# A change to a kernel

A Trainium2 kernel in raw Bass. Each change is traced through the code before it is run; then its result is given, and at the end why.

## The inputs

From the reference program:

~~~python
kernel_name = 'mk_conv_seq_d2_conv_nhwc256_r4_544317'
~~~

The reference program's inputs, by name, type and shape:

~~~text
x: float32 [4, 16, 16, 64]
L0_conv_gn_scale: float32 [64]
L0_conv_gn_bias: float32 [64]
L0_conv_w_qkv: float32 [64, 192]
L0_conv_w_out: float32 [64, 64]
L0_conv_b_out: float32 [64]
L1_conv_gamma: float32 [64]
L1_conv_beta: float32 [64]
L1_conv_Wq: float32 [64, 64]
L1_conv_bq: float32 [64]
L1_conv_Wk: float32 [64, 64]
L1_conv_bk: float32 [64]
L1_conv_Wv: float32 [64, 64]
L1_conv_bv: float32 [64]
L1_conv_Wp: float32 [64, 64]
L1_conv_bp: float32 [64]
~~~

## The kernel

This version passes the check below. Parts that the changes do not touch are left out, as marked.

~~~python
from contextlib import ExitStack
import numpy as np
import concourse.bass as bass
from concourse import mybir
F32 = mybir.dt.float32
F32R = mybir.dt.float32r
ALU = mybir.AluOpType
ACT = mybir.ActivationFunctionType
AX_X = mybir.AxisListType.X
B, N, C = 4, 256, 64
HALF = 128
HEADS = 4
HD = C // HEADS
PAIRS = HEADS // 2
GROUPS = 8
# ... lines 16 to 23 stand in the diff
def _place(*names_and_widths):
    for name, width in names_and_widths:
        _cols[name] = (_width[0], _width[0] + width)
        _width[0] += width
    return _width[0]
BN = 6
# ... lines 30 to 48 stand in the diff
    with ExitStack() as ctx:
        def sb(name, shape, dt=F32):
            return ctx.enter_context(nc.sbuf_tensor(name, shape, dt))
        def sem(name):
            return ctx.enter_context(nc.semaphore(name))
        par = sb("par", [128, WIDTH])
        def P(name):
            a, z = _cols[name]
            return par[:, a:z]
# ... lines 58 to 76 stand in the diff
        share_r = sb("share_r", [C, 128], F32R)
        idle = sb("idle", [128, 128], mybir.dt.bfloat16)
        eye = sb("eye", [128, 128])
        warm = sb("warm", [128, 1])
        half = sb("half", [C, B])
        bn = sb("bn", [C, 2, B, 6])
# ... lines 83 to 85 left out
        rstd = sb("rstd", [C, 2, B])
        sc = sb("sc", [C, 2, B])
# ... lines 88 to 95 stand in the diff
        ot = sb("ot", [128, B, N])
        rden = sb("rden", [128, B, 8])
        rn = sb("rn", [128, B, 8, 32])
        rt = sb("rt", [128, B, N])
        xn1 = sb("xn1", [C, B, N])
        xs1 = sb("xs1", [128, B, N], F32R)
        qs1 = sb("qs1", [128, B, N], F32R)
        kh1, kl1 = sb("kh1", [128, B, N], F32R), sb("kl1", [128, B, N], F32R)
        vn = sb("vn", [128, B, 2, 2, C + 1])
        nmax1 = sb("nmax1", [128, B, 2], F32R)
# ... lines 106 to 113 stand in the diff
        x_in = [sem(f"x_in{i}") for i in range(2)]
        a_in, b_in, c_in = sem("a_in"), sem("b_in"), sem("c_in")
        out_sent = sem("out_sent")
        const_ready = sem("const_ready")
# ... lines 118 to 124 stand in the diff
        var_ready, rstd_ready = sem("var_ready"), sem("rstd_ready")
# ... lines 126 to 133 stand in the diff
        pv_made, y_made = sem("pv_made"), sem("y_made")
        ot_ready, rden_ready, rn_ready, rt_ready = sem("ot_ready"), sem("rden_ready"), sem("rn_ready"), sem("rt_ready")
        xn1_ready, xhi1_ready, xs1_ready = sem("xn1_ready"), sem("xhi1_ready"), sem("xs1_ready")
        xs1_early = sem("xs1_early")
        q1_made, k1_made, vn_made = sem("q1_made"), sem("k1_made"), sem("vn_made")
        q1_hi, k1_hi, vn_ready = sem("q1_hi"), sem("k1_hi"), sem("vn_ready")
        q1_ready, k1_ready = sem("q1_ready"), sem("k1_ready")
        s1_made, s1_max = sem("s1_made"), sem("s1_max")
# ... lines 142 to 159 stand in the diff
            return slice(t * HALF, (t + 1) * HALF)
        def o1_tile(b, *half):
            tiles = 2 - len(half)
            return bank("PV1", b, *half)[:, 0, 0:tiles * (C + 1)].rearrange("p (t c) -> p t c", t=tiles)
        CHAINS = [(0, 0, 1), (0, 1, B)] + [(1, b, b + 1) for b in range(B)]
        CHAINS0 = len(CHAINS) - B
        def chain_of(layer, b):
            return next(i for i, (l, a, z) in enumerate(CHAINS) if l == layer and a <= b < z)
# ... lines 168 to 181 left out
        def _(pool):
# ... lines 183 to 192 left out
            nc.gpsimd.memset(half[:], -0.5).then_inc(const_ready, 1)
            nc.gpsimd.memset(share[:], 1 / 32).then_inc(const_ready, 1)
            nc.gpsimd.memset(v0[:], 1.0).then_inc(const_ready, 1)
# ... lines 196 to 248 stand in the diff
            act.dma_start(par[:, END_A:END_B], params[:, END_A:END_B]).then_inc(b_in, 16)
            act.wait_ge(idle_ready, 1)
# ... lines 251 to 264 stand in the diff
                act.wait_ge(c_in, 16)
                nc.scalar.copy(w1_h[:], wide1()).then_inc(w1_hi, 1)
# ... lines 267 to 274 stand in the diff
                nc.scalar.activation(xs0[0:C, 0, :], xin[:, 0, :], ACT.Identity,
                                     bias=tb[:, 0, 0:1], scale=sc[:, 0, 0:1]).then_inc(xhi_ready, 1)
            def x_norm(b):
                act.wait_ge(x_in[1], 16)
                act.wait_ge(sc_ready, chain_of(0, b) + 1)
                act.wait_ge(tb_ready, chain_of(0, b) + 1)
                nc.scalar.activation(xn0[:, b, :], xin[:, b, :], ACT.Identity,
                                     bias=tb[:, 0, b:b + 1], scale=sc[:, 0, b:b + 1]).then_inc(xn_ready, 1)
# ... lines 283 to 304 stand in the diff
                act.wait_ge(sc_ready, chain_of(1, b) + 1)
                act.wait_ge(tb_ready, chain_of(1, b) + 1)
                nc.scalar.activation(xn1[:, b, :], bank_y[0:C, 0:N], ACT.Identity,
                                     bias=tb[:, 1, b:b + 1], scale=sc[:, 1, b:b + 1]).then_inc(xn1_ready, 1)
            def x_hi1(b):
                act.wait_ge(xn1_ready, b + 1)
# ... lines 311 to 325 stand in the diff
                    nc.scalar.activation(pt1[:, b, :, token_tiles(half[0])], bank("T1", b, *half)[:, 0, :].rearrange("p (t n) -> p t n", t=2),
# ... lines 327 to 341 stand in the diff
            def then(ins):
                ins.then_inc(dve_step, 1)
                steps[0] += 1
                dve.wait_ge(dve_step, steps[0])
            def dve_then(ins):
                ins.then_inc(dve_step, 1)
# ... lines 348 to 369 stand in the diff
                for b in range(a, z):
                    ins = nc.vector.bn_aggr(mv[:, layer, b, :], hop_tile(i)[0:C, b - a].rearrange("p m s -> p (m s)"))
                ins.then_inc(var_ready, 1)
# ... lines 373 to 389 left out
            def x_norm(b):
                dve.wait_ge(tb_ready, 1)
                nc.vector.tensor_scalar(xn0[:, 0, :], xin[:, 0, :], sc[:, 0, 0:1], tb[:, 0, 0:1],
                                        ALU.mult, ALU.add).then_inc(xn_ready, 1)
            def x_lo(b):
                dve.wait_ge(xn_ready, 1)
                dve.wait_ge(xhi_ready, 1)
                nc.vector.tensor_tensor(xs0[C:128, 0, :], xn0[:, 0, :], xs0[0:C, 0, :].bitcast(F32),
# ... lines 398 to 421 stand in the diff
                dve.wait_ge(pv_made, b + 1)
                nc.vector.transpose(ot[:, b, :], bank_o[:, 0:N]).then_inc(ot_ready, 1)
            def out_denominator(b):
                dve.wait_ge(ot_ready, b + 1)
                nc.vector.reciprocal(rden[:, b, :], blocks(b)[:, :, HD]).then_inc(rden_ready, 1)
            def out_divided(b):
                dve.wait_ge(rden_ready, b + 1)
                dve.wait_ge(const_ready, 6)
                nc.vector.tensor_tensor(rn[:, b, :, 0:HD], blocks(b)[:, :, 0:HD],
                                        rden[:, b, :].unsqueeze(2).broadcast_to([128, 8, HD]), ALU.mult).then_inc(rn_ready, 1)
            def out_turned_back(b):
                dve.wait_ge(rn_ready, b + 1)
                nc.vector.transpose(rt[:, b, :], rn[:, b, :, :].rearrange("p k r -> p (k r)")).then_inc(rt_ready, 1)
            def blocks(b):
                return ot[:, b, :].rearrange("p (k r) -> p k r", r=32)
            def x_lo1(b):
                dve.wait_ge(xhi1_ready, b + 1)
                nc.vector.tensor_tensor(xs1[C:128, b, :], xn1[:, b, :], xs1[0:C, b, :].bitcast(F32),
# ... lines 440 to 450 stand in the diff
                if half:
                    nc.vector.tensor_reduce(nmax1[:, b, half[0]:half[0] + 1], bank("S1", b, *half)[:, 0, :], AX_X, ALU.max,
                                            negate=True).then_inc(s1_max, 1)
                else:
                    nc.vector.tensor_reduce(nmax1[:, b, :], bank("S1", b)[:, :, :], AX_X, ALU.max,
                                            negate=True).then_inc(s1_max, 1)
            def final(b, *half):
# ... lines 458 to 461 left out
                for i, t in enumerate(tiles):
                    ins = nc.vector.scalar_tensor_tensor(res[:, b, t, :], o1[:, i, 0:C], rden1[:, b, t:t + 1],
# ... lines 464 to 482 stand in the diff
                layer, a, z = CHAINS[i]
                pe.wait_ge(a_in, 16)
# ... lines 485 to 487 left out
                pe.wait_ge(const_ready, 1)
# ... lines 489 to 497 stand in the diff
                else:
                    pe.wait_ge(xs_ready, b)
            def x_split1(b):
                if b < LO1_POOL:
# ... lines 502 to 560 stand in the diff
                if b >= 1:
# ... lines 562 to 567 left out
            def y_input(b):
# ... lines 569 to 574 left out
                pe.matmul(bank_y[:, 0:N], wvn_h[:, 1:3, :].rearrange("p g c -> p (g c)"), xs0[:, b, :],
# ... lines 576 to 588 stand in the diff
                q_or_k1("Q1", b, 0, q1_made)
# ... lines 590 to 613 stand in the diff
                    mm = pe.matmul(o, q_t, kl1[:, b, :], start=False, stop=True)
# ... lines 615 to 621 stand in the diff
                    o, queries = o[:, 0, :].rearrange("p (t n) -> p t n", t=2), token_tiles(t)
                    pe.matmul(o, nmax1[:, b, t:t + 1].broadcast_to([128, 128]),
# ... lines 624 to 628 left out
                for j in range(2):
                    for part in (kh1, kl1):
                        mm = pe.matmul(o[:, j, :], part[:, b, token_tiles(j)], qs1[:, b, queries],
                                       start=False, stop=(j == 1 and part is kl1), skip_group_check=True)
                mm.then_inc(t1_made, 1)
# ... lines 634 to 640 stand in the diff
                        mm = pe.matmul(o1[:, i, :], pt1[:, b, j, token_tiles(t)], vn[:, b, j, 0, :],
                                       start=(j == 0), stop=(j == 1))
                mm.then_inc(pv1_made, 1)
            def keep_warm(times):
# ... lines 645 to 664 stand in the diff
    import concourse.bacc as bacc
    from concourse.bass_utils import run_bass_kernel_spmd
    params = np.zeros((128, WIDTH), np.float32)
    def put(name, value, rows=slice(0, 128)):
        a, z = _cols[name]
        params[rows, a:z] = value
    def twice(w):
        return np.concatenate([w, w], axis=0)
# ... lines 673 to 677 left out
    put("member", np.repeat(member, BN, axis=1), slice(0, C))
    for i, vec in ((V_SCALE0, L0_conv_gn_scale), (V_BIAS0, L0_conv_gn_bias),
# ... lines 680 to 694 stand in the diff
    put("p1", twice(np.asarray(L1_conv_Wp)))
    put("bp", np.asarray(L1_conv_bp)[None, :])
# ... lines 697 to 699 left out
    ins = [nc.dram_tensor(n, a.shape, mybir.dt.from_np(a.dtype), kind="ExternalInput").ap() for n, a in arrays.items()]
# ... lines 701 to 703 left out
~~~

## The check

Each version is built for the chip and then run in the instruction-level simulator with its race detector on. The run must end, and the outputs must be finite and agree with the reference within bounds. A version can fail by a data race, a semaphore race, a deadlock, NaN or inf, wrong values, a read of memory that it has not written, or a refusal by the build. The simulator fills memory that was never written with NaN and refuses most reads of bytes that still belong to an earlier tile.

## Change 1, to the kernel above

~~~diff
--- before.py
+++ after.py
@@ -16,8 +16,6 @@
 SCALE = float(C) ** -0.5
 EPS0, EPS1 = 1e-5, 1e-3
 HW = 32
-RING = 4
-PROJ = 2
 LO1_POOL = 3
 _cols = {}
 _width = [0]
@@ -30,19 +28,31 @@
 MEMBERS = C // GROUPS
 HOPW = MEMBERS * BN
 END_A = _place(("group", 128), ("vec", 16), ("member", HOPW))
-END_B = _place(("qkv0", 3 * C), ("ksub", 128))
-WIDTH = _place(("qk1", 2 * C), ("eye2", C), ("v1t", 2 * C), ("p1", C), ("bp", C), ("out0", C))
+END_B = _place(("qkv0", 3 * C))
+WIDTH = _place(("qk1", 2 * C), ("eye2", C), ("v1t", 2 * C), ("p1", C), ("bp", C), ("out0", 2 * C))
 V_SCALE0, V_BIAS0, V_SCALE1, V_BIAS1, V_BQ, V_BK, V_BV, V_QMASK = range(8)
 def _tiles(text):
     return tuple((name, *map(int, numbers)) for name, *numbers in (word.split(".") for word in text.split()))
-RING_TILES = _tiles("""
-    S.0.0 S.0.1 S.0.2 S.0.3 T.0.0 T.0.1 T.0.2 T.0.3 S.1.0 S.1.1 S.1.2 T.1.0 T.1.1 S.1.3
-    T.1.2 S.2.0 T.1.3 S.2.1 S.2.2 T.2.0 S.2.3 T.2.1 T.2.2 S.3.0 T.2.3 S.3.1 S.3.2 T.3.0 T.3.1 S.3.3
-    T.3.2 T.3.3 S1.0 S1.1 T1.0 T1.1 S1.2 PV1.0 PV1.1 T1.2 S1.3.0 S1.3.1 PV1.2 T1.3.0 T1.3.1 PV1.3.0
-    PV1.3.1""")
-PROJ_TILES = _tiles("""
-    K.0 Q.0 WV K.1 Q.1 V.0 Q.2 K.2 V.1 Q.3 K.3 V.2 V.3 Q1.0 K1.0 Q1.1 K1.1 VN.0 VN.1 Q1.2 K1.2 VN.2
-    Q1.3 K1.3 VN.3""")
+BANKS = tuple(map(_tiles, (
+    """
+        WV S.0.3 T.0.3 T.1.2 S.2.2 S.3.3 T.3.3 S1.0 Q1.2 Q1.3 T1.3.1
+    """,
+    """
+        QK.0 V.1 T.0.2 S.1.0 T.1.0 S.3.2 T.3.2 VN.0 VN.1 K1.2 PV1.1 S1.3.1
+    """,
+    """
+        V.0 QK.1 QK.3 S.2.1 T.2.1 S.3.1 Q1.0 T1.0 PV1.0 T1.2 PV1.3.0
+    """,
+    """
+        S.0.0 T.0.0 S.1.2 S.1.1 T.1.1 T.2.2 V.3 K1.0 S1.1 S1.2 S1.3.0 PV1.3.1
+    """,
+    """
+        S.0.1 T.0.1 V.2 T.1.3 T.2.0 S.3.0 T.3.0 K1.1 T1.1 VN.3 PV1.2
+    """,
+    """
+        S.0.2 QK.2 S.1.3 S.2.0 S.2.3 T.2.3 T.3.1 Q1.1 VN.2 K1.3 T1.3.0
+    """,
+)))
 def tokens(dram):
     return dram.rearrange("b h w c -> b (h w) c").rearrange("b (p t) c -> p b (t c)", t=2)
 def build(nc, x, params, out):
@@ -58,19 +68,18 @@
         def V(i, rows=C):
             a = _cols["vec"][0] + i
             return par[0:rows, a:a + 1]
-        def wide0(i):
-            return P("qkv0")[:, i * C:(i + 1) * C].rearrange("p (m h d) -> p m h d", m=PAIRS, h=2).unsqueeze(3).broadcast_to(
-                [128, PAIRS, 2, 4, HD])
+        def wide0():
+            return P("qkv0")[:, 0:2 * C].rearrange("p (i h d) -> p i h d", i=2, h=HEADS).unsqueeze(3).broadcast_to(
+                [128, 2, HEADS, 2, HD])
         def wide1():
             return P("qk1").rearrange("p (i c) -> p i c", i=2).unsqueeze(2).broadcast_to([128, 2, 2, C])
         xin = sb("xin", [C, B, N])
-        wqk_h, wqk_l = (sb(n, [128, 2, PAIRS, 2, 4, HD], F32R) for n in ("wqk_h", "wqk_l"))
+        wqk_h, wqk_l = (sb(n, [128, 2, HEADS, 2, HD], F32R) for n in ("wqk_h", "wqk_l"))
         wv0_h, wv0_l = sb("wv0_h", [128, C], F32R), sb("wv0_l", [128, C], F32R)
         w1_h, w1_l = sb("w1_h", [128, 2, 2, C], F32R), sb("w1_l", [128, 2, 2, C], F32R)
         wvn_h = sb("wvn_h", [128, 3, C], F32R)
         wvp_l = sb("wvp_l", [128, C], F32R)
         ident = sb("ident", [128, 128], F32R)
-        ksub = sb("ksub", [128, 128], F32R)
         row = sb("row", [C, C])
         row_s = sb("row_s", [C, C], F32R)
         share = sb("share", [C, 128])
@@ -88,8 +97,8 @@
         tb = sb("tb", [C, 2, B])
         xn0 = sb("xn0", [C, B, N])
         xs0 = sb("xs0", [128, B, N], F32R)
-        qs = sb("qs", [128, B, PAIRS, N], F32R)
-        ks = sb("ks", [128, B, PAIRS, N], F32R)
+        qk = sb("qk", [128, B, 2, N], F32R)
+        kl = sb("kl", [128, B, N], F32R)
         v0 = sb("v0", [128, B, 2, HEADS, HW])
         nmax = sb("nmax", [128, B, HEADS, 2], F32R)
         pt = sb("pt", [128, B, HEADS, 2, N])
@@ -106,8 +115,7 @@
         pt1 = sb("pt1", [128, B, 2, N])
         rden1 = sb("rden1", [128, B, 2])
         res = sb("res", [128, B, 2, C])
-        ring = [ctx.enter_context(nc.psum_tensor(f"ring{i}", [128, 2, N], F32)) for i in range(RING)]
-        proj = [ctx.enter_context(nc.psum_tensor(f"proj{i}", [128, 512], F32)) for i in range(PROJ)]
+        banks = [ctx.enter_context(nc.psum_tensor(f"bank{i}", [128, 2, N], F32)) for i in range(len(BANKS))]
         bank_y = ctx.enter_context(nc.psum_tensor("bank_y", [128, 512], F32))
         bank_o = ctx.enter_context(nc.psum_tensor("bank_o", [128, 512], F32))
         HOP = N
@@ -118,7 +126,7 @@
         spread_zero = sem("spread_zero")
         idle_ready, eye_zero, eye_ready = sem("idle_ready"), sem("eye_zero"), sem("eye_ready")
         split_consts = sem("split_consts")
-        w0_hi, wq_lo, wk_lo, wv_lo = sem("w0_hi"), sem("wq_lo"), sem("wk_lo"), sem("wv_lo")
+        w0_hi, w0_lo, wv_hi, wv_lo = sem("w0_hi"), sem("w0_lo"), sem("wv_hi"), sem("wv_lo")
         w1_hi, w1_lo = sem("w1_hi"), sem("w1_lo")
         wvp_made, wvp_hi, wvp_ready = sem("wvp_made"), sem("wvp_hi"), sem("wvp_ready")
         spread_ready, spread_hop, nmean_ready = sem("spread_ready"), sem("spread_hop"), sem("nmean_ready")
@@ -126,8 +134,8 @@
         sc_ready, tb_ready = sem("sc_ready"), sem("tb_ready")
         xn_ready, xhi_ready = sem("xn_ready"), sem("xhi_ready")
         xs_ready0, xs_ready = sem("xs_ready0"), sem("xs_ready")
-        q_made, k_made, k_less, v_made = sem("q_made"), sem("k_made"), sem("k_less"), sem("v_made")
-        q_hi, k_hi = sem("q_hi"), sem("k_hi")
+        qk_made, v_made = sem("qk_made"), sem("v_made")
+        qk_hi = sem("qk_hi")
         q_ready, k_ready, v_ready = sem("q_ready"), sem("k_ready"), sem("v_ready")
         s_made, s_max = sem("s_made"), sem("s_max")
         t_made, exp_done = sem("t_made"), sem("exp_done")
@@ -142,18 +150,20 @@
         t1_made, exp1_done, pv1_made = sem("t1_made"), sem("exp1_done"), sem("pv1_made")
         res_ready = sem("res_ready")
         dve_step = sem("dve_step")
-        read_by = {"S": s_max, "T": exp_done, "S1": s1_max, "T1": exp1_done,
-                   "WV": wvp_ready, "Q": q_ready, "K": k_ready, "V": v_ready, "Q1": q1_ready,
-                   "K1": k1_ready, "VN": vn_ready, "PV1": res_ready}
+        read_by = {"S": s_max, "T": exp_done, "S1": s1_max, "T1": exp1_done, "WV": wvp_ready, "QK": k_ready,
+                   "V": v_ready, "Q1": q1_ready, "K1": k1_ready, "VN": vn_ready, "PV1": res_ready}
+        def turn_of(b, h):
+            return HEADS * b + (h if b % 2 == 0 else (h + 2) % HEADS) + 1
         def bank(*tile):
-            if tile in RING_TILES:
-                return ring[RING_TILES.index(tile) % RING]
-            return proj[PROJ_TILES.index(tile) % PROJ]
-        def wait_bank(pe, tiles, *tile):
-            before = tiles.index(tile) - (RING if tiles is RING_TILES else PROJ)
-            if before >= 0:
-                name, image, part = (*tiles[before], 0, 0)[:3]
-                pe.wait_ge(read_by[name], (HEADS * image if name in ("S", "T") else image) + part + 1)
+            return next(bank for bank, tiles in zip(banks, BANKS) if tile in tiles)
+        def flat(*tile):
+            return bank(*tile).rearrange("p t n -> p (t n)")
+        def wait_bank(pe, *tile):
+            tiles = next(tiles for tiles in BANKS if tile in tiles)
+            at = tiles.index(tile)
+            if at > 0:
+                name, image, part = (*tiles[at - 1], 0, 0)[:3]
+                pe.wait_ge(read_by[name], turn_of(image, part) if name in ("S", "T") else image + part + 1)
         def nth(b, half=0):
             return b + half + 1
         def token_tiles(t):
@@ -196,53 +206,37 @@
             nc.gpsimd.memset(rn[:, :, :, HD:HD + 1], 1.0).then_inc(const_ready, 1)
             nc.gpsimd.memset(rn[:, :, :, HD + 1:32], 0.0).then_inc(const_ready, 1)
             nc.gpsimd.memset(vn[:], 1.0).then_inc(const_ready, 1)
+            last = []
+            def pool_wait():
+                if last:
+                    pool.wait_ge(*last[-1])
             def inverse_std(i):
                 layer, a, z = CHAINS[i]
                 pool.wait_ge(const_ready, 2)
+                pool_wait()
                 pool.wait_ge(var_ready, i + 1)
                 nc.gpsimd.tensor_tensor(rstd[:, layer, a:z], mv[:, layer, a:z, 1], half[:, a:z],
                                         ALU.pow).then_inc(rstd_ready, 1)
+                last.append((rstd_ready, i + 1))
             def x_lo(b):
+                pool_wait()
                 pool.wait_ge(xhi_ready, b + 1)
                 nc.gpsimd.tensor_tensor(xs0[C:128, b, :], xn0[:, b, :], xs0[0:C, b, :].bitcast(F32),
                                         ALU.subtract).then_inc(xs_ready, 1)
+                last.append((xs_ready, b))
             def x_lo1(b):
+                pool_wait()
                 pool.wait_ge(xhi1_ready, b + 1)
                 nc.gpsimd.tensor_tensor(xs1[C:128, b, :], xn1[:, b, :], xs1[0:C, b, :].bitcast(F32),
                                         ALU.subtract).then_inc(xs1_early, 1)
-            def weights_q_lo():
-                pool.wait_ge(w0_hi, 2)
-                nc.gpsimd.tensor_tensor(wqk_l[:, 0], wide0(0), wqk_h[:, 0].bitcast(F32), ALU.subtract).then_inc(wq_lo, 1)
+                last.append((xs1_early, b + 1))
             def weights1_lo():
+                pool_wait()
                 pool.wait_ge(w1_hi, 1)
                 nc.gpsimd.tensor_tensor(w1_l[:], wide1(), w1_h[:].bitcast(F32), ALU.subtract).then_inc(w1_lo, 1)
-            inverse_std(0)
-            pool.wait_ge(rstd_ready, 1)
-            weights_q_lo()
-            pool.wait_ge(wq_lo, 1)
-            inverse_std(1)
-            pool.wait_ge(rstd_ready, 2)
-            x_lo(1)
-            pool.wait_ge(xs_ready, 1)
-            x_lo(2)
-            pool.wait_ge(xs_ready, 2)
-            x_lo(3)
-            pool.wait_ge(xs_ready, 3)
-            weights1_lo()
-            pool.wait_ge(w1_lo, 1)
-            inverse_std(2)
-            pool.wait_ge(rstd_ready, 3)
-            x_lo1(0)
-            pool.wait_ge(xs1_early, 1)
-            inverse_std(3)
-            pool.wait_ge(rstd_ready, 4)
-            x_lo1(1)
-            pool.wait_ge(xs1_early, 2)
-            inverse_std(4)
-            pool.wait_ge(rstd_ready, 5)
-            x_lo1(2)
-            pool.wait_ge(xs1_early, 3)
-            inverse_std(5)
+                last.append((w1_lo, 1))
+            inverse_std(0); weights1_lo(); inverse_std(1); x_lo(1); x_lo(2); x_lo(3); inverse_std(2); x_lo1(0)
+            inverse_std(3); x_lo1(1); inverse_std(4); x_lo1(2); inverse_std(5)
         @block.scalar
         def _(act):
             act.dma_start(par[:, 0:END_A], params[:, 0:END_A]).then_inc(a_in, 16)
@@ -251,14 +245,13 @@
             nc.scalar.activation(warm[:], idle[:, 0:1], ACT.Exp)
             def weights0_hi():
                 act.wait_ge(b_in, 16)
-                nc.scalar.copy(wqk_h[:, 1], wide0(1)).then_inc(w0_hi, 1)
-                nc.scalar.copy(wqk_h[:, 0], wide0(0)).then_inc(w0_hi, 1)
-                nc.scalar.copy(wv0_h[:], P("qkv0")[:, 2 * C:3 * C]).then_inc(w0_hi, 1)
+                nc.scalar.copy(wqk_h[:], wide0()).then_inc(w0_hi, 1)
+            def weights_v_hi():
+                act.wait_ge(b_in, 16)
+                nc.scalar.copy(wv0_h[:], P("qkv0")[:, 2 * C:3 * C]).then_inc(wv_hi, 1)
             def constants():
                 act.wait_ge(eye_ready, 1)
-                act.wait_ge(b_in, 16)
                 nc.scalar.copy(ident[:], eye[:]).then_inc(split_consts, 1)
-                nc.scalar.copy(ksub[:], P("ksub")).then_inc(split_consts, 1)
                 act.wait_ge(const_ready, 3)
                 nc.scalar.copy(share_r[:], share[:]).then_inc(split_consts, 1)
             def weights1_hi():
@@ -267,8 +260,8 @@
                 nc.scalar.copy(wvn_h[:, 1:3, :], P("eye2").unsqueeze(1).broadcast_to([128, 2, C])).then_inc(w1_hi, 1)
             def weights_vp_hi():
                 act.wait_ge(wvp_made, 1)
-                nc.scalar.copy(wvn_h[:, 0, :], bank("WV")[:, 0:C]).then_inc(wvp_hi, 1)
-            def x_norm_hi():
+                nc.scalar.copy(wvn_h[:, 0, :], flat("WV")[:, 0:C]).then_inc(wvp_hi, 1)
+            def x_norm_hi(b=0):
                 act.wait_ge(x_in[0], 16)
                 act.wait_ge(sc_ready, 1)
                 act.wait_ge(tb_ready, 1)
@@ -283,22 +276,16 @@
             def x_hi(b):
                 act.wait_ge(xn_ready, b + 1)
                 nc.scalar.copy(xs0[0:C, b, :], xn0[:, b, :]).then_inc(xhi_ready, 1)
-            def q_hi_part(b):
-                act.wait_ge(q_made, b + 1)
-                nc.scalar.copy(qs[:, b, :, :], bank("Q", b)[:, :].rearrange("p (m n) -> p m n", m=PAIRS)).then_inc(q_hi, 1)
-            def k_hi_part(b):
-                act.wait_ge(k_made, b + 1)
-                nc.scalar.copy(ks[:, b, :, :], bank("K", b)[:, :].rearrange("p (m n) -> p m n", m=PAIRS)).then_inc(k_hi, 1)
-            def k_all(b):
-                act.wait_ge(k_less, b + 1)
-                nc.scalar.copy(ks[:, b, :, :], bank("K", b)[:, :].rearrange("p (m n) -> p m n", m=PAIRS)).then_inc(k_ready, 1)
+            def qk_hi_part(b):
+                act.wait_ge(qk_made, b + 1)
+                nc.scalar.copy(qk[:, b, :, :], bank("QK", b)[:, :, :]).then_inc(qk_hi, 1)
             def v_copy(b):
                 act.wait_ge(const_ready, 4)
                 act.wait_ge(v_made, b + 1)
                 nc.scalar.copy(v0[:, b, :, :, 0:HD],
-                               bank("V", b)[:, 0:2 * C].rearrange("p (t h d) -> p t h d", t=2, h=HEADS)).then_inc(v_ready, 1)
+                               flat("V", b)[:, 0:2 * C].rearrange("p (t h d) -> p t h d", t=2, h=HEADS)).then_inc(v_ready, 1)
             def exp(b, h):
-                act.wait_ge(t_made, HEADS * b + h + 1)
+                act.wait_ge(t_made, turn_of(b, h))
                 nc.scalar.activation(pt[:, b, h, :, :], bank("T", b, h)[:, :, :], ACT.Exp,
                                      scale=SCALE).then_inc(exp_done, 1)
             def x_norm1(b):
@@ -311,15 +298,15 @@
                 nc.scalar.copy(xs1[0:C, b, :], xn1[:, b, :]).then_inc(xhi1_ready, 1)
             def q_hi1_part(b):
                 act.wait_ge(q1_made, b + 1)
-                nc.scalar.activation(qs1[0:C, b, :], bank("Q1", b)[0:C, 0:N], ACT.Identity, bias=V(V_BQ)).then_inc(q1_hi, 1)
+                nc.scalar.activation(qs1[0:C, b, :], flat("Q1", b)[0:C, 0:N], ACT.Identity, bias=V(V_BQ)).then_inc(q1_hi, 1)
             def k_hi1_part(b):
                 act.wait_ge(k1_made, b + 1)
-                nc.scalar.activation(kh1[:, b, :], bank("K1", b)[:, 0:N], ACT.Identity, bias=V(V_BK, 128)).then_inc(k1_hi, 1)
+                nc.scalar.activation(kh1[:, b, :], flat("K1", b)[:, 0:N], ACT.Identity, bias=V(V_BK, 128)).then_inc(k1_hi, 1)
             def vn_copy(b):
                 act.wait_ge(vn_made, b + 1)
                 act.wait_ge(const_ready, 7)
                 nc.scalar.copy(vn[:, b, :, :, 0:C],
-                               bank("VN", b)[:, 0:N].rearrange("p (t g c) -> p t g c", t=2, g=2)).then_inc(vn_ready, 1)
+                               flat("VN", b)[:, 0:N].rearrange("p (t g c) -> p t g c", t=2, g=2)).then_inc(vn_ready, 1)
             def exp1(b, *half):
                 act.wait_ge(t1_made, nth(b, *half))
                 if half:
@@ -327,15 +314,14 @@
                                          ACT.Exp, scale=SCALE).then_inc(exp1_done, 1)
                 else:
                     nc.scalar.activation(pt1[:, b, :, :], bank("T1", b)[:, :, :], ACT.Exp, scale=SCALE).then_inc(exp1_done, 1)
-            weights0_hi(); constants(); x_norm_hi(); weights1_hi(); k_hi_part(0); x_norm(1)
-            q_hi_part(0); x_hi(1); k_all(0); weights_vp_hi(); x_norm(2); x_norm(3); k_hi_part(1); x_hi(2); q_hi_part(1)
-            exp(0, 0); k_all(1); exp(0, 1); exp(0, 2); v_copy(0); exp(0, 3); q_hi_part(2); k_hi_part(2)
-            x_hi(3); k_all(2); exp(1, 0); exp(1, 1); exp(1, 2); exp(1, 3); v_copy(1); q_hi_part(3); exp(2, 0)
-            k_hi_part(3); x_norm1(0); k_all(3); exp(2, 1); exp(2, 2); x_hi1(0); exp(2, 3); v_copy(2)
-            v_copy(3); exp(3, 0); x_norm1(1); q_hi1_part(0); x_hi1(1); k_hi1_part(0); exp(3, 1); exp(3, 2)
-            exp(3, 3); q_hi1_part(1); k_hi1_part(1); x_norm1(2); vn_copy(0); x_hi1(2); vn_copy(1)
-            k_hi1_part(2); q_hi1_part(2); exp1(0); exp1(1); x_norm1(3); x_hi1(3); vn_copy(2); q_hi1_part(3)
-            k_hi1_part(3); exp1(2); vn_copy(3); exp1(3, 0); exp1(3, 1)
+            constants(); weights0_hi(); weights_v_hi(); weights1_hi(); x_norm_hi(0); weights_vp_hi()
+            qk_hi_part(0); v_copy(0); x_norm(1); x_hi(1); x_norm(2); x_hi(2); x_norm(3); x_hi(3)
+            qk_hi_part(1); v_copy(1); qk_hi_part(2); exp(0, 0); exp(0, 1); qk_hi_part(3); exp(0, 2); exp(0, 3)
+            v_copy(2); exp(1, 2); exp(1, 3); exp(1, 0); exp(1, 1); exp(2, 0); exp(2, 1); exp(2, 2); exp(2, 3)
+            v_copy(3); x_norm1(0); x_hi1(0); exp(3, 2); exp(3, 3); exp(3, 0); exp(3, 1); q_hi1_part(0)
+            vn_copy(0); k_hi1_part(0); x_norm1(1); x_hi1(1); k_hi1_part(1); q_hi1_part(1); vn_copy(1)
+            x_norm1(2); x_hi1(2); exp1(0); k_hi1_part(2); q_hi1_part(2); vn_copy(2); exp1(1); x_norm1(3)
+            x_hi1(3); k_hi1_part(3); q_hi1_part(3); vn_copy(3); exp1(2); exp1(3, 0); exp1(3, 1)
         @block.vector
         def _(dve):
             steps = [0]
@@ -348,22 +334,22 @@
                 steps[0] += 1
             def dve_wait():
                 dve.wait_ge(dve_step, steps[0])
-            def group_spread(i):
+            def stats(b):
+                dve.wait_ge(x_in[min(b, 1)], 16)
+                dve_then(nc.vector.bn_stats(bn[:, 0, b, :], xin[:, b, :]))
+            def stats1(b):
+                dve.wait_ge(y_made, b + 1)
+                dve_then(nc.vector.bn_stats(bn[:, 1, b, :], bank_y[0:C, 0:N]))
+                spread_out(chain_of(1, b))
+            def spread_out(i):
                 layer, a, z = CHAINS[i]
-                for b in range(a, z):
-                    ins = nc.vector.bn_stats(bn[:, layer, b, :], xin[:, b, :] if layer == 0 else bank_y[0:C, 0:N])
-                then(ins)
+                dve_wait()
+                dve.wait_ge(a_in, 16)
                 dve.wait_ge(const_ready, 1)
                 nc.vector.tensor_tensor(spread[0:C, layer, a:z], P("member")[0:C, :].rearrange("p (m s) -> p m s", m=MEMBERS).unsqueeze(1).broadcast_to(
                                         [C, z - a, MEMBERS, BN]),
                                         bn[:, layer, a:z, :].unsqueeze(2).broadcast_to([C, z - a, MEMBERS, BN]),
                                         ALU.mult).then_inc(spread_ready, 1)
-            def stats(i):
-                dve.wait_ge(x_in[i], 16)
-                group_spread(i)
-            def stats1(b):
-                dve.wait_ge(y_made, b + 1)
-                group_spread(chain_of(1, b))
             def group_var(i):
                 layer, a, z = CHAINS[i]
                 dve.wait_ge(spread_hop, i + 1)
@@ -398,24 +384,27 @@
                                         ALU.subtract).then_inc(xs_ready0, 1)
             def weights0_lo():
                 dve.wait_ge(w0_hi, 1)
-                nc.vector.tensor_tensor(wqk_l[:, 1], wide0(1), wqk_h[:, 1].bitcast(F32), ALU.subtract).then_inc(wk_lo, 1)
+                nc.vector.tensor_tensor(wqk_l[:], wide0(), wqk_h[:].bitcast(F32), ALU.subtract).then_inc(w0_lo, 1)
             def weights_v_lo():
-                dve.wait_ge(w0_hi, 3)
+                dve.wait_ge(wv_hi, 1)
                 nc.vector.tensor_tensor(wv0_l[:], P("qkv0")[:, 2 * C:3 * C], wv0_h[:].bitcast(F32), ALU.subtract).then_inc(wv_lo, 1)
             def weights_vp_lo():
                 dve.wait_ge(wvp_hi, 1)
-                nc.vector.tensor_tensor(wvp_l[:], bank("WV")[:, 0:C], wvn_h[:, 0, :].bitcast(F32), ALU.subtract)
-                then(nc.vector.tensor_tensor(row[:], bank("WV")[0:C, 128:128 + C], P("bp")[0:C, :], ALU.add))
+                nc.vector.tensor_tensor(wvp_l[:], flat("WV")[:, 0:C], wvn_h[:, 0, :].bitcast(F32), ALU.subtract)
+                then(nc.vector.tensor_tensor(row[:], flat("WV")[0:C, 128:128 + C], P("bp")[0:C, :], ALU.add))
                 then(nc.vector.tensor_copy(row_s[:], row[:]))
                 nc.vector.scalar_tensor_tensor(row_s[:], row_s[:].bitcast(F32), V(V_QMASK), row[:],
                                                ALU.mult, ALU.add).then_inc(wvp_ready, 1)
             def q_lo(b):
-                dve.wait_ge(q_hi, b + 1)
-                nc.vector.scalar_tensor_tensor(qs[:, b, :, :], qs[:, b, :, :].bitcast(F32), V(V_QMASK, 128),
-                                               bank("Q", b)[:, :].rearrange("p (m n) -> p m n", m=PAIRS),
-                                               ALU.mult, ALU.add).then_inc(q_ready, 1)
+                dve.wait_ge(qk_hi, b + 1)
+                nc.vector.scalar_tensor_tensor(qk[:, b, 0, :], qk[:, b, 0, :].bitcast(F32), V(V_QMASK, 128),
+                                               bank("QK", b)[:, 0, :], ALU.mult, ALU.add).then_inc(q_ready, 1)
+            def k_lo(b):
+                dve.wait_ge(qk_hi, b + 1)
+                nc.vector.tensor_tensor(kl[:, b, :], bank("QK", b)[:, 1, :], qk[:, b, 1, :].bitcast(F32),
+                                        ALU.subtract).then_inc(k_ready, 1)
             def smax(b, h):
-                dve.wait_ge(s_made, HEADS * b + h + 1)
+                dve.wait_ge(s_made, turn_of(b, h))
                 nc.vector.tensor_reduce(nmax[:, b, h, :], bank("S", b, h)[:, :, :], AX_X, ALU.max,
                                         negate=True).then_inc(s_max, 1)
             def out_turned(b):
@@ -440,11 +429,11 @@
                                         ALU.subtract).then_inc(xs1_ready, 1)
             def q_lo1(b):
                 dve.wait_ge(q1_hi, b + 1)
-                nc.vector.scalar_tensor_tensor(qs1[C:128, b, :], bank("Q1", b)[0:C, 0:N], V(V_BQ),
+                nc.vector.scalar_tensor_tensor(qs1[C:128, b, :], flat("Q1", b)[0:C, 0:N], V(V_BQ),
                                                qs1[0:C, b, :].bitcast(F32), ALU.add, ALU.subtract).then_inc(q1_ready, 1)
             def k_lo1(b):
                 dve.wait_ge(k1_hi, b + 1)
-                nc.vector.scalar_tensor_tensor(kl1[:, b, :], bank("K1", b)[:, 0:N], V(V_BK, 128), kh1[:, b, :].bitcast(F32),
+                nc.vector.scalar_tensor_tensor(kl1[:, b, :], flat("K1", b)[:, 0:N], V(V_BK, 128), kh1[:, b, :].bitcast(F32),
                                                ALU.add, ALU.subtract).then_inc(k1_ready, 1)
             def smax1(b, *half):
                 dve.wait_ge(s1_made, nth(b, *half))
@@ -464,19 +453,18 @@
                                                          vn[:, b, t, 1, 0:C], ALU.mult, ALU.add)
                 ins.then_inc(res_ready, 1)
             dve.wait_ge(a_in, 16)
-            stats(0); group_var(0); weights0_lo(); scale_shift(0); x_norm(0); stats(1); x_lo(0); group_var(1)
-            scale_shift(1)
-            q_lo(0); smax(0, 0); weights_vp_lo(); smax(0, 1); smax(0, 2); smax(0, 3); q_lo(1); weights_v_lo(); smax(1, 0)
-            smax(1, 1); smax(1, 2); q_lo(2); out_turned(0); out_denominator(0); out_divided(0)
-            out_turned_back(0); smax(1, 3); smax(2, 0); stats1(0); smax(2, 1); smax(2, 2)
-            group_var(2); q_lo(3); scale_shift(2); smax(2, 3); out_turned(1); out_denominator(1)
-            out_divided(1); out_turned_back(1); smax(3, 0); stats1(1); smax(3, 1); smax(3, 2)
-            group_var(3); out_turned(2); out_denominator(2); scale_shift(3); out_divided(2)
-            out_turned_back(2); smax(3, 3); q_lo1(0); stats1(2); k_lo1(0); group_var(4)
-            q_lo1(1); k_lo1(1); scale_shift(4); out_turned(3); out_denominator(3); out_divided(3)
-            out_turned_back(3); smax1(0); stats1(3); smax1(1); q_lo1(2); group_var(5)
-            k_lo1(2); scale_shift(5); smax1(2); x_lo1(3); final(0); final(1); q_lo1(3); k_lo1(3); smax1(3, 0)
-            smax1(3, 1); final(2); final(3, 0); final(3, 1)
+            stats(0); spread_out(0); group_var(0); stats(1); stats(2); scale_shift(0); stats(3); x_norm(0)
+            spread_out(1); x_lo(0); weights0_lo(); group_var(1); weights_v_lo(); weights_vp_lo(); q_lo(0)
+            scale_shift(1); k_lo(0); smax(0, 0); smax(0, 1); smax(0, 2); smax(0, 3); q_lo(1); k_lo(1); q_lo(2)
+            k_lo(2); q_lo(3); smax(1, 2); smax(1, 3); k_lo(3); smax(1, 0); smax(1, 1); smax(2, 0); smax(2, 1)
+            out_turned(0); out_denominator(0); out_divided(0); smax(2, 2); smax(2, 3); out_turned_back(0)
+            smax(3, 2); out_turned(1); smax(3, 3); stats1(0); out_denominator(1); smax(3, 0); group_var(2)
+            out_divided(1); out_turned_back(1); scale_shift(2); smax(3, 1); out_turned(2); out_denominator(2)
+            out_divided(2); out_turned_back(2); stats1(1); group_var(3); scale_shift(3); q_lo1(0)
+            out_turned(3); k_lo1(0); out_denominator(3); out_divided(3); stats1(2); out_turned_back(3)
+            group_var(4); smax1(0); scale_shift(4); q_lo1(1); k_lo1(1); stats1(3); smax1(1); group_var(5)
+            k_lo1(2); q_lo1(2); scale_shift(5); final(0); x_lo1(3); smax1(2); final(1); k_lo1(3); q_lo1(3)
+            smax1(3, 0); smax1(3, 1); final(2); final(3, 0); final(3, 1)
         @block.tensor
         def _(pe):
             def hop(i):
@@ -489,9 +477,9 @@
                 pe.matmul(hop_tile(i), P("group"), spread[:, layer, a:z], start=True, stop=True).then_inc(spread_hop, 1)
             def weights_vp():
                 pe.wait_ge(c_in, 16)
-                wait_bank(pe, PROJ_TILES, "WV")
-                pe.matmul(bank("WV")[:, 0:C], P("v1t")[0:C, :], P("p1")[0:C, :], start=True, stop=True)
-                pe.matmul(bank("WV")[0:C, 128:128 + C], V(V_BV).broadcast_to([C, C]), P("p1")[0:C, :], start=True, stop=True).then_inc(wvp_made, 1)
+                wait_bank(pe, "WV")
+                pe.matmul(flat("WV")[:, 0:C], P("v1t")[0:C, :], P("p1")[0:C, :], start=True, stop=True)
+                pe.matmul(flat("WV")[0:C, 128:128 + C], V(V_BV).broadcast_to([C, C]), P("p1")[0:C, :], start=True, stop=True).then_inc(wvp_made, 1)
             def x_split(b):
                 if b == 0:
                     pe.wait_ge(xs_ready0, 1)
@@ -502,59 +490,74 @@
                     pe.wait_ge(xs1_early, b + 1)
                 else:
                     pe.wait_ge(xs1_ready, b - LO1_POOL + 1)
-            def q_or_k(kind, b, i, low, made):
-                pe.wait_ge(low, 1)
+            def qk_(b):
+                pe.wait_ge(w0_lo, 1)
                 x_split(b)
-                wait_bank(pe, PROJ_TILES, kind, b)
-                for p in range(PAIRS):
-                    o = bank(kind, b)[:, p * N:(p + 1) * N]
-                    pe.matmul(o, wqk_h[:, i, p].rearrange("p h r d -> p (h r d)"), xs0[:, b, :], start=(p == 0), stop=False, skip_group_check=True)
-                    mm = pe.matmul(o, wqk_l[:, i, p].rearrange("p h r d -> p (h r d)"), xs0[:, b, :], start=False, stop=True, skip_group_check=True)
-                mm.then_inc(made, 1)
-            def q(b):
-                q_or_k("Q", b, 0, wq_lo, q_made)
-            def k(b):
-                q_or_k("K", b, 1, wk_lo, k_made)
-            def k_minus_hi(b):
-                pe.wait_ge(k_hi, b + 1)
-                pe.wait_ge(split_consts, 2)
-                pe.matmul(bank("K", b)[:, :], ksub[:, :], ks[:, b, :, :].rearrange("p m n -> p (m n)"),
-                          start=False, stop=True, skip_group_check=True).then_inc(k_less, 1)
+                wait_bank(pe, "QK", b)
+                for i in range(2):
+                    for w in (wqk_h, wqk_l):
+                        mm = pe.matmul(bank("QK", b)[:, i, :], w[:, i].rearrange("p h r d -> p (h r d)"), xs0[:, b, :],
+                                       start=(i == 0 and w is wqk_h), stop=(i == 1 and w is wqk_l), skip_group_check=True)
+                mm.then_inc(qk_made, 1)
             def v(b):
                 pe.wait_ge(wv_lo, 1)
                 x_split(b)
-                wait_bank(pe, PROJ_TILES, "V", b)
+                wait_bank(pe, "V", b)
                 for t in range(2):
-                    o = bank("V", b)[:, t * C:(t + 1) * C]
+                    o = flat("V", b)[:, t * C:(t + 1) * C]
                     x_t = xs0[:, b, t * HALF:(t + 1) * HALF]
                     pe.matmul(o, x_t, wv0_h[:, :], start=True, stop=False)
                     mm = pe.matmul(o, x_t, wv0_l[:, :], start=False, stop=True)
                 mm.then_inc(v_made, 1)
             def rows(h):
-                return slice(64 * (h % 2), 64 * (h % 2) + 64)
-            def scores(b, h):
+                return slice(HW * h, HW * (h + 1))
+            def heads(j):
+                return 2 * j, 2 * j + 1
+            def scores_wait(b, j):
                 pe.wait_ge(q_ready, b + 1)
                 pe.wait_ge(k_ready, b + 1)
-                wait_bank(pe, RING_TILES, "S", b, h)
+                for h in heads(j):
+                    wait_bank(pe, "S", b, h)
+            def scores_step(b, h, t, low):
+                mm = pe.matmul(bank("S", b, h)[:, t, :], qk[rows(h), b, 0, t * HALF:(t + 1) * HALF],
+                               kl[rows(h), b, :] if low else qk[rows(h), b, 1, :], start=(t == 0 and not low),
+                               stop=(t == 1 and low), skip_group_check=True)
+                if t == 1 and low:
+                    mm.then_inc(s_made, 1)
+            def scores(b, j):
+                scores_wait(b, j)
                 for t in range(2):
-                    mm = pe.matmul(bank("S", b, h)[:, t, :], qs[rows(h), b, h // 2, t * HALF:(t + 1) * HALF],
-                                   ks[rows(h), b, h // 2, :], start=True, stop=True)
-                mm.then_inc(s_made, 1)
+                    for low in (False, True):
+                        for h in heads(j):
+                            scores_step(b, h, t, low)
             def minus_max(o, nm):
                 for t in range(2):
                     pe.matmul(o[:, :, t * HALF:(t + 1) * HALF], nm[:, t:t + 1].broadcast_to([128, 128]),
                               ident[:, :].unsqueeze(1).broadcast_to([128, 2, 128]),
                               start=(t == 0), stop=False, skip_group_check=True)
-            def scores_t(b, h):
-                pe.wait_ge(s_max, HEADS * b + h + 1)
-                wait_bank(pe, RING_TILES, "T", b, h)
+            def maxima(b, j):
                 pe.wait_ge(split_consts, 1)
-                o = bank("T", b, h)
-                minus_max(o, nmax[:, b, h, :])
+                for h in heads(j):
+                    pe.wait_ge(s_max, turn_of(b, h))
+                    wait_bank(pe, "T", b, h)
+                    minus_max(bank("T", b, h), nmax[:, b, h, :])
+            def scores_t_step(b, h, t, low):
+                mm = pe.matmul(bank("T", b, h)[:, t, :], (kl[rows(h), b] if low else qk[rows(h), b, 1])[:, t * HALF:(t + 1) * HALF],
+                               qk[rows(h), b, 0, :], start=False, stop=(t == 1 and low), skip_group_check=True)
+                if t == 1 and low:
+                    mm.then_inc(t_made, 1)
+            def scores_t(b, j):
                 for t in range(2):
-                    mm = pe.matmul(o[:, t, :], ks[rows(h), b, h // 2, t * HALF:(t + 1) * HALF],
-                                   qs[rows(h), b, h // 2, :], start=False, stop=(t == 1), skip_group_check=True)
-                mm.then_inc(t_made, 1)
+                    for low in (False, True):
+                        for h in heads(j):
+                            scores_t_step(b, h, t, low)
+            def scores_both(b, j, b2, j2):
+                scores_wait(b2, j2)
+                for t in range(2):
+                    for low in (False, True):
+                        for h, h2 in zip(heads(j), heads(j2)):
+                            scores_t_step(b, h, t, low)
+                            scores_step(b2, h2, t, low)
             def pv(b):
                 pe.wait_ge(v_ready, b + 1)
                 pe.wait_ge(exp_done, HEADS * (b + 1))
@@ -576,13 +579,13 @@
                           start=True, stop=False, skip_group_check=True)
             def y(b):
                 pe.wait_ge(rt_ready, b + 1)
-                pe.matmul(bank_y[0:C, 0:N], P("out0"), rt[:, b, :], start=False, stop=True,
+                pe.matmul(bank_y[:, 0:N], P("out0"), rt[:, b, :], start=False, stop=True,
                           skip_group_check=True).then_inc(y_made, 1)
             def q_or_k1(kind, b, i, made):
                 pe.wait_ge(w1_lo, 1)
                 x_split1(b)
-                wait_bank(pe, PROJ_TILES, kind, b)
-                o = bank(kind, b)[:, 0:N]
+                wait_bank(pe, kind, b)
+                o = flat(kind, b)[:, 0:N]
                 pe.matmul(o, w1_h[:, i].rearrange("p r c -> p (r c)"), xs1[:, b, :], start=True, stop=False)
                 pe.matmul(o, w1_l[:, i].rearrange("p r c -> p (r c)"), xs1[:, b, :], start=False, stop=True).then_inc(made, 1)
             def q1(b):
@@ -590,24 +593,24 @@
             def k1(b):
                 q_or_k1("K1", b, 1, k1_made)
             def vn1(b):
-                pe.wait_ge(split_consts, 3)
+                pe.wait_ge(split_consts, 2)
                 pe.wait_ge(wvp_ready, 1)
                 x_split1(b)
-                wait_bank(pe, PROJ_TILES, "VN", b)
+                wait_bank(pe, "VN", b)
                 for t in range(2):
                     x_t = xs1[:, b, t * HALF:(t + 1) * HALF]
-                    o = bank("VN", b)[:, t * 2 * C:(t + 1) * 2 * C]
+                    o = flat("VN", b)[:, t * 2 * C:(t + 1) * 2 * C]
                     pe.matmul(o, x_t, wvn_h[:, 0:2, :].rearrange("p g c -> p (g c)"), start=(t == 0), stop=False,
                               skip_group_check=True)
                     pe.matmul(o[:, 0:C], x_t, wvp_l[:, :], start=False, stop=False, skip_group_check=True)
-                mm = pe.matmul(bank("VN", b)[:, 0:N].rearrange("p (t g c) -> p t g c", t=2, g=2)[:, :, 1, :], share_r[:, :],
+                mm = pe.matmul(flat("VN", b)[:, 0:N].rearrange("p (t g c) -> p t g c", t=2, g=2)[:, :, 1, :], share_r[:, :],
                                row_s[:, :].unsqueeze(1).broadcast_to([C, 2, C]), start=False, stop=True,
                                skip_group_check=True)
                 mm.then_inc(vn_made, 1)
             def scores1(b, *half):
                 pe.wait_ge(q1_ready, b + 1)
                 pe.wait_ge(k1_ready, b + 1)
-                wait_bank(pe, RING_TILES, "S1", b, *half)
+                wait_bank(pe, "S1", b, *half)
                 for i, t in enumerate(half or (0, 1)):
                     o, q_t = bank("S1", b, *half)[:, i, :], qs1[:, b, t * HALF:(t + 1) * HALF]
                     pe.matmul(o, q_t, kh1[:, b, :], start=True, stop=False)
@@ -615,7 +618,7 @@
                 mm.then_inc(s1_made, 1)
             def scores1_t(b, *half):
                 pe.wait_ge(s1_max, nth(b, *half))
-                wait_bank(pe, RING_TILES, "T1", b, *half)
+                wait_bank(pe, "T1", b, *half)
                 o = bank("T1", b, *half)
                 if half:
                     t = half[0]
@@ -634,7 +637,7 @@
             def pv1(b, *half):
                 pe.wait_ge(vn_ready, b + 1)
                 pe.wait_ge(exp1_done, nth(b, *half))
-                wait_bank(pe, RING_TILES, "PV1", b, *half)
+                wait_bank(pe, "PV1", b, *half)
                 o1 = o1_tile(b, *half)
                 for i, t in enumerate(half or (0, 1)):
                     for j in range(2):
@@ -645,20 +648,16 @@
                 for _ in range(times):
                     pe.matmul(bank_o[:, 0:128], idle[:, :], idle[:, :], start=True, stop=True)
             pe.wait_ge(idle_ready, 1)
-            keep_warm(20); hop(0); keep_warm(16); hop(1); k(0); keep_warm(4); q(0); k_minus_hi(0); y_input(0)
-            keep_warm(14)
-            scores(0, 0); scores(0, 1); weights_vp(); k(1); scores(0, 2); scores(0, 3); q(1); scores_t(0, 0); k_minus_hi(1)
-            scores_t(0, 1); scores_t(0, 2); scores_t(0, 3); scores(1, 0); v(0); scores(1, 1); q(2)
-            scores(1, 2); k(2); pv(0); k_minus_hi(2); scores_t(1, 0); scores_t(1, 1); scores(1, 3)
-            scores_t(1, 2); scores(2, 0); y(0); scores_t(1, 3); scores(2, 1); scores(2, 2); v(1);
-            q(3); scores_t(2, 0); hop(2); scores(2, 3); k(3); pv(1); k_minus_hi(3); scores_t(2, 1)
-            scores_t(2, 2); y_input(1); scores(3, 0); scores_t(2, 3); y(1); v(2); scores(3, 1); scores(3, 2)
-            pv(2); hop(3); v(3); scores_t(3, 0); scores_t(3, 1); scores(3, 3); q1(0)
-            k1(0); y_input(2); y(2); scores_t(3, 2); scores_t(3, 3); q1(1); k1(1)
-            hop(4); pv(3); vn1(0); scores1(0); vn1(1); y_input(3); y(3); scores1(1); q1(2); k1(2)
-            scores1_t(0); hop(5); scores1_t(1); vn1(2); scores1(2); pv1(0); pv1(1)
-            q1(3); k1(3); scores1_t(2); vn1(3); scores1(3, 0); scores1(3, 1); pv1(2); scores1_t(3, 0)
-            scores1_t(3, 1); pv1(3, 0); pv1(3, 1)
+            keep_warm(26); hop(0); keep_warm(15); weights_vp(); keep_warm(7); hop(1); keep_warm(9); qk_(0)
+            keep_warm(4); y_input(0); v(0); keep_warm(27); scores(0, 0); keep_warm(5); scores(0, 1)
+            keep_warm(3); qk_(1); v(1); maxima(0, 0); qk_(2); scores_t(0, 0); maxima(0, 1); qk_(3)
+            scores_t(0, 1); scores(1, 1); v(2); scores(1, 0); maxima(1, 1); scores_both(1, 1, 2, 0); pv(0)
+            maxima(1, 0); scores_both(1, 0, 2, 1); maxima(2, 0); scores_both(2, 0, 3, 1); pv(1); maxima(2, 1)
+            y(0); scores_both(2, 1, 3, 0); maxima(3, 1); hop(2); v(3); pv(2); scores_t(3, 1); y_input(1)
+            maxima(3, 0); y(1); scores_t(3, 0); k1(0); hop(3); q1(0); vn1(0); pv(3); y_input(2); y(2)
+            scores1(0); k1(1); q1(1); hop(4); vn1(1); scores1_t(0); y_input(3); y(3); scores1(1); k1(2); q1(2)
+            hop(5); vn1(2); scores1_t(1); pv1(0); scores1(2); pv1(1); k1(3); q1(3); vn1(3); scores1_t(2)
+            scores1(3, 0); scores1(3, 1); pv1(2); scores1_t(3, 0); scores1_t(3, 1); pv1(3, 0); pv1(3, 1)
 def kernel(x, L0_conv_gn_scale, L0_conv_gn_bias, L0_conv_w_qkv, L0_conv_w_out, L0_conv_b_out,
            L1_conv_gamma, L1_conv_beta, L1_conv_Wq, L1_conv_bq, L1_conv_Wk, L1_conv_bk,
            L1_conv_Wv, L1_conv_bv, L1_conv_Wp, L1_conv_bp):
@@ -680,15 +679,13 @@
                    (V_SCALE1, L1_conv_gamma), (V_BIAS1, L1_conv_beta), (V_BQ, L1_conv_bq),
                    (V_BK, L1_conv_bk), (V_BV, L1_conv_bv)):
         params[:, _cols["vec"][0] + i] = twice(np.asarray(vec))
-    part = np.arange(128) % 64 // HD
-    params[:, _cols["vec"][0] + V_QMASK] = np.where(part >= 2, -1.0, 0.0)
-    put("ksub", np.diag(np.where(part % 2 == 1, -1.0, 0.0)))
+    params[:, _cols["vec"][0] + V_QMASK] = np.where(np.arange(128) % HW >= HD, -1.0, 0.0)
     qkv = np.asarray(L0_conv_w_qkv).reshape(C, HEADS, 3, HD)
     put("qkv0", twice(qkv.transpose(0, 2, 1, 3).reshape(C, 3 * C)))
     w_out = np.zeros((HEADS, 32, C), np.float32)
     w_out[:, 0:HD, :] = np.asarray(L0_conv_w_out).reshape(HEADS, HD, C)
     w_out[0, HD, :] = np.asarray(L0_conv_b_out)
-    put("out0", w_out.reshape(128, C))
+    put("out0", np.tile(w_out.reshape(128, C), (1, 2)))
     put("qk1", twice(np.concatenate([np.asarray(L1_conv_Wq), np.asarray(L1_conv_Wk)], axis=1)))
     put("eye2", twice(np.eye(C)))
     put("v1t", np.tile(np.asarray(L1_conv_Wv).T, (2, 2)))
~~~

### Trace

1. The diff in its order.
   - Constants: RING and PROJ go; six explicit bank lists (BANKS) replace RING_TILES and PROJ_TILES. "ksub" leaves the parameters and "out0" widens to 2*C.
   - Buffers: `wqk_h/l` become [128, 2, HEADS, 2, HD]; `qk` [128,B,2,N] and `kl` [128,B,N] replace `qs` and `ks`.
   - PSUM: six tensors `bank0..5`, plus `bank_y` and `bank_o`.
   - Semaphores: w0_lo, wv_hi, qk_made, qk_hi are new. `turn_of` and `flat` are new too, and `wait_bank` is rewritten.
   - Pool: `pool_wait` chaining, with weights1_lo moved forward.
   - ACT: weights, qk_hi_part, v_copy, exp thresholds, order.
   - DVE: stats split into `stats` and `spread_out`; q_lo and k_lo; order.
   - PE: qk_, paired scores, maxima, scores_both, y on 128 columns, order.
   - Host: QMASK by `% HW`, out0 tiled twice.

2. Space. PSUM is 6 + 2 = 8 tensors of one 2 KiB bank, exactly the eight banks that the Trainium skill's PSUM page gives. In SBUF, qs and ks took 8 KiB each; qk takes 8 KiB and kl 4 KiB, so use shrinks.

3. Is every tile placed once? S and T: all 16 each. QK, V, Q1, K1, VN: 0 to 3. S1, T1, PV1: 0, 1, 2, 3.0, 3.1. WV stands in bank 0. No `next` is left empty.

4. Does `turn_of` match the orders? Odd images give h=2,3,0,1 the turns 1,2,3,4 after 4b. DVE runs smax(1,2),(1,3),(1,0),(1,1), then image 2 in order, then (3,2),(3,3),(3,0),(3,1). ACT's exp has the same order. PE issues scores(1,1), scores(1,0), then pairs (2,0),(2,1),(3,1),(3,0); T goes (0,0),(0,1),(1,1),(1,0),(2,0),(2,1),(3,1),(3,0). All agree.

5. Can the start cycle? hop(0) feeds group_var(0), Pool's inverse_std(0), scale_shift(0), x_norm(0). `weights_vp` stands before hop(1), so ACT's weights_vp_hi is satisfied. Pool does weights1_lo (w1_hi 1) before inverse_std(1). qk_(0) needs w0_lo and xs_ready0, both ahead of q_lo(0) on DVE. ACT's x_norm(1) needs sc_ready 2, and scale_shift(1) follows q_lo(0), whose qk_hi_part(0) precedes x_norm(1). No cycle.

6. Middle of layer 0. S.0.3 waits wvp_ready 1. QK.1 waits v_ready 1, V.1 waits k_ready 1. QK.2 waits s_max 3. T.0.2 waits v_ready 2, and v_copy(1) comes before any exp. QK.3 waits k_ready 2. S.1.3 waits k_ready 3, and k_lo(2) precedes smax(1,2). S.1.1 waits s_max 5 from S.1.2, issued earlier. T.1.3 waits v_ready 3. S.2.1 waits k_ready 4, from k_lo(3), after smax(1,3), whose scores(1,1) is already issued. S.3.3 waits s_max 11: smax(2,2) stands behind out_divided(0), needing pv(0), issued earlier. S.3.1 waits exp 10. v(3) waits exp 11. All come from earlier work.

7. Layer change. ACT's x_norm1(0) precedes exp(3,2) and needs scale_shift(2), hence hop(2). DVE reaches group_var(2) after smax(3,0), whose scores_both(2,1,3,0) precedes hop(2). y(0) precedes it too. maxima(3,0) needs s_max 16; smax(3,1) follows scale_shift(2), not y(1). q1(0) waits s_max turn_of(3,1)=16.

8. Last trips. T1.2 waits res_ready 1: final(0) precedes x_lo1(3). k1(3) waits xs1_ready 1, which needs x_hi1(3) and scale_shift(5), fed by hop(5) before it. S1.3.1 waits res_ready 2, from final(1), whose pv1(1) is earlier. VN.3 waits exp1 2, PV1.2 waits vn_ready 4, PV1.3.0 waits exp1 3. The run ends.

9. Does one `read_by` semaphore cover QK's three readers? k_lo waits qk_hi, covering ACT. q_lo(b) precedes k_lo(b) on DVE, a strict FIFO queue by the Trainium skill's TensorE page; that alone says little of completion. But weights_vp_lo likewise lets its first WV reader be covered by the later DVE instruction's increment. It closes with slight residue.

10. Accumulation flags. For S: start at (t=0, hi) clears the bank; t=0 low adds; t=1 hi has start=False and overwrites clear bits; t=1 low adds. In T, minus_max starts at t=0 and covers all columns. qk_ follows the S pattern. These agree with the zero region in the PSUM page of the Trainium skill.

11. Could different row tiles meet in one bank? rows(h) is 32h to 32h+32, starting at 0, 32, 64 or 96. In scores_both(1,1,2,0) the pairs are T.1.2 (bank 0) with S.2.0 (bank 5), and T.1.3 (bank 4) with S.2.1 (bank 2). Pair (2,0,3,1) uses 4/1 and 2/0; (1,0,2,1) uses 1/0 and 3/5; (2,1,3,0) uses 3/4 and 5/2. Always four distinct banks in one `scores_both`, and within one T tile the bank gets only its own head's rows after the full-height minus_max; tiles of different heads that follow each other in one bank are ordered by `wait_bank`'s wait.

12. Values. Each head has 16 rows with mask 0 (rounded q) and 16 with mask -1 (q minus rounded q). k's high part sits in both copies and kl holds the remainder, so two products give all four terms. For `row_s`, 32 of 64 partitions still carry high and 32 low, and share is 1/32, so the sum holds. out0 repeated only fills rows 64..127 of bank_y; readers take 0:C.

13. Dropped waits and operands. constants() loses b_in, yet now copies only eye and share. `split_consts` 2 now means share_r. DVE's `spread_out` has dve_wait after dve_then, so bn is complete. kl's inputs are one PSUM and one SBUF operand, legal on VectorE. wide0() keeps four free dims. `flat` rearranges the tensor itself instead of a slice; the programming notes show `tensor.rearrange`.

14. hop_tile, the head of y_input and the part of pv after `if b >= 1:` are left out, so not all their waits are visible. No hop falls between a y_input and its y, so no group there is cleared.

15. Weighing: no cycle, uncovered bank reuse or wrong threshold was found. The riskiest access is QK bank reuse after q_lo's read, closed by `k_ready` behind q_lo on the same queue. The forecast is a pass, with unseen waits around bank_y as the residue.

Verdict before the run: it passes the check (chance of passing: 81 in 100).

### Result

The version passed the check. It also gave the right result on a Trainium2 chip.

## Why change 1 passed

A near version failed with a data race:

~~~text
PsumBankConflict: PSUM bank conflict (core 0): Activation READ(bank4) and the earlier PE WRITE(bank4) both use PSUM bank 4, partitions 0-31, and nothing orders them: the earlier instruction is PE instruction #288 and engine Activation is only synchronized with PE instructions through #278.
Prior Instruction I-918 :  PE Matmult out=[dt.float32@bank4_set+256:[[512, 128], [1, 256]]] in=[dt.float32r@qk_set+1024:[[2048, 32], [1, 256]], dt.float32r@kl_set+640:[[1024, 32], [1, 128]]] start_tensor_calc=False stop_tensor_calc=True tile_size=(32, 128) tile_position=(0, 0)  update:S[t_made]++1
[cut]
~~~

From that version to this one (the hunks that bear on the fault; 2 others are left out):

~~~diff
--- before.py
+++ after.py
@@ -36,20 +36,20 @@
 BANKS = tuple(map(_tiles, (
     """
-        WV QK.1 S.1.3 T.0.3 S.2.3 T.2.2 T.3.0 T1.0 T1.1 K1.3 PV1.3.0
+        WV S.0.3 T.0.3 T.1.2 S.2.2 S.3.3 T.3.3 S1.0 Q1.2 Q1.3 T1.3.1
     """,
     """
-        QK.0 V.1 S.1.2 S.1.1 T.1.2 S.3.2 S.3.0 Q1.0 VN.0 Q1.1 PV1.0 T1.2 S1.3.1
+        QK.0 V.1 T.0.2 S.1.0 T.1.0 S.3.2 T.3.2 VN.0 VN.1 K1.2 PV1.1 S1.3.1
     """,
     """
-        V.0 S.0.3 QK.3 T.1.1 T.2.3 T.3.1 S1.1 S1.2 PV1.2 PV1.3.1
+        V.0 QK.1 QK.3 S.2.1 T.2.1 S.3.1 Q1.0 T1.0 PV1.0 T1.2 PV1.3.0
     """,
     """
-        S.0.0 T.0.0 V.2 T.0.2 T.1.3 S.3.3 S.3.1 T.3.2 K1.1 Q1.2 Q1.3 T1.3.0
+        S.0.0 T.0.0 S.1.2 S.1.1 T.1.1 T.2.2 V.3 K1.0 S1.1 S1.2 S1.3.0 PV1.3.1
     """,
     """
-        S.0.1 T.0.1 S.1.0 S.2.0 S.2.2 T.2.0 K1.0 VN.1 VN.2 VN.3 T1.3.1
+        S.0.1 T.0.1 V.2 T.1.3 T.2.0 S.3.0 T.3.0 K1.1 T1.1 VN.3 PV1.2
     """,
     """
-        S.0.2 QK.2 V.3 S.2.1 T.1.0 T.2.1 T.3.3 S1.0 K1.2 PV1.1 S1.3.0
+        S.0.2 QK.2 S.1.3 S.2.0 S.2.3 T.2.3 T.3.1 Q1.1 VN.2 K1.3 T1.3.0
     """,
 )))
@@ -649,14 +649,14 @@
                     pe.matmul(bank_o[:, 0:128], idle[:, :], idle[:, :], start=True, stop=True)
             pe.wait_ge(idle_ready, 1)
-            keep_warm(26); hop(0); keep_warm(15); weights_vp(); keep_warm(7); hop(1); keep_warm(8); qk_(0)
-            v(0); y_input(0); keep_warm(33); scores(0, 0); keep_warm(5); scores(0, 1); keep_warm(3); qk_(1)
-            v(1); maxima(0, 0); qk_(2); scores_t(0, 0); scores(1, 1); qk_(3); v(2); scores(1, 0); maxima(0, 1)
-            v(3); scores_t(0, 1); scores(2, 0); maxima(1, 1); pv(0); scores_t(1, 1); scores(2, 1)
-            maxima(1, 0); y(0); scores_both(1, 0, 3, 1); hop(2); maxima(2, 0); pv(1); maxima(2, 1); y_input(1)
-            scores_both(2, 1, 3, 0); scores_t(2, 0); y(1); q1(0); k1(0); maxima(3, 1); hop(3); scores_t(3, 1)
-            pv(2); maxima(3, 0); vn1(0); y_input(2); scores_t(3, 0); y(2); k1(1); scores1(0); q1(1); hop(4)
-            pv(3); vn1(1); scores1_t(0); scores1(1); y_input(3); y(3); k1(2); pv1(0); hop(5); q1(2)
-            scores1_t(1); vn1(2); scores1(2); pv1(1); scores1_t(2); q1(3); k1(3); vn1(3); pv1(2)
-            scores1(3, 0); scores1(3, 1); scores1_t(3, 0); scores1_t(3, 1); pv1(3, 0); pv1(3, 1)
+            keep_warm(26); hop(0); keep_warm(15); weights_vp(); keep_warm(7); hop(1); keep_warm(9); qk_(0)
+            keep_warm(4); y_input(0); v(0); keep_warm(27); scores(0, 0); keep_warm(5); scores(0, 1)
+            keep_warm(3); qk_(1); v(1); maxima(0, 0); qk_(2); scores_t(0, 0); maxima(0, 1); qk_(3)
+            scores_t(0, 1); scores(1, 1); v(2); scores(1, 0); maxima(1, 1); scores_both(1, 1, 2, 0); pv(0)
+            maxima(1, 0); scores_both(1, 0, 2, 1); maxima(2, 0); scores_both(2, 0, 3, 1); pv(1); maxima(2, 1)
+            y(0); scores_both(2, 1, 3, 0); maxima(3, 1); hop(2); v(3); pv(2); scores_t(3, 1); y_input(1)
+            maxima(3, 0); y(1); scores_t(3, 0); k1(0); hop(3); q1(0); vn1(0); pv(3); y_input(2); y(2)
+            scores1(0); k1(1); q1(1); hop(4); vn1(1); scores1_t(0); y_input(3); y(3); scores1(1); k1(2); q1(2)
+            hop(5); vn1(2); scores1_t(1); pv1(0); scores1(2); pv1(1); k1(3); q1(3); vn1(3); scores1_t(2)
+            scores1(3, 0); scores1(3, 1); pv1(2); scores1_t(3, 0); scores1_t(3, 1); pv1(3, 0); pv1(3, 1)
 def kernel(x, L0_conv_gn_scale, L0_conv_gn_bias, L0_conv_w_qkv, L0_conv_w_out, L0_conv_b_out,
            L1_conv_gamma, L1_conv_beta, L1_conv_Wq, L1_conv_bq, L1_conv_Wk, L1_conv_bk,
~~~

`exp(b, h)` waits only for a count, `act.wait_ge(t_made, turn_of(b, h))`, so the count means the intended tile only if PE finishes T tiles in that order. In this version PE runs `scores_both(2, 0, 3, 1)` before `scores_both(2, 1, 3, 0)`. T.2.0, T.2.1, T.2.2 and T.2.3 therefore bring `t_made` to 9, 10, 11 and 12, which are the values of `turn_of`, and ACT's exps of image 2 run in the same order.

The near version issued `scores_both(2, 1, 3, 0); scores_t(2, 0)`. T.2.2 then made the ninth increment and T.2.0 the eleventh. `exp(2, 0)` waited for 9, so it could read T.2.0 before it was made. The message fits: `qk_set+1024` is image 2, `kl_set+640` is image 2 with t = 1, `tile_position=(0, 0)` is head 0, and the matmul raises `t_made`. T.2.0 lies in bank 4 in that version's list. The reading instruction is cut from the message, and the near version's ACT order is not printed. The numbers still fit `exp(2, 0)`: in PE's order the last matmul of T.2.0 comes ten matmuls after the T.2.2 matmul that gave count 9, as #288 comes ten after #278.

The rule comes from the code (a counted wait names no tile) and the message (PE write and ACT read of a bank unordered). The PSUM page also asks for a semaphore guard by bank and quadrant.

The trace in hindsight. Step 4 decided it: it set PE's T order "(0,0),(0,1),(1,1),(1,0),(2,0),(2,1),(3,1),(3,0)" beside `turn_of` and ACT's exp order, the very match the near version loses. Step 15 nevertheless names QK bank reuse as the riskiest access; the near version broke at `t_made`. Step 9 rests partly on a guess, that a later Vector instruction's increment covers the earlier reader; the pass shows the checker accepts it, no more. Step 14 rests on left-out lines for `hop_tile`, `y_input` and `pv`; the pass shows no checker fault there.

To carry over. When a change reorders tiles that share one counting semaphore, list the producer's increments in issue order and check that each consumer's threshold is reached by its own tile, not just by some tile.
